# A change to a kernel

A Trainium2 kernel in raw Bass. Each change is traced through the code before it is run; then its result is given, and at the end why.

## The inputs

From the reference program:

~~~python
kernel_name = 'mk_seq_preln_d1_jaxref_r4_13ca23'
~~~

The reference program's inputs, by name, type and shape:

~~~text
L0_attn_x: float32 [8, 512, 256]
L0_attn_wq: float32 [256, 256]
L0_attn_wk: float32 [256, 256]
L0_attn_wv: float32 [256, 256]
L0_attn_wo: float32 [256, 256]
L0_attn_wg1: float32 [256, 128]
L0_attn_wg2: float32 [128, 256]
L0_attn_norm_w: float32 [256]
L0_ffn_centroids: float32 [8, 256]
L0_ffn_ln_g: float32 [8, 256]
L0_ffn_ln_b: float32 [8, 256]
L0_ffn_w1: float32 [8, 1024, 256]
L0_ffn_b1: float32 [8, 1024]
L0_ffn_w2: float32 [8, 256, 1024]
L0_ffn_b2: float32 [8, 256]
~~~

## The kernel

This version passes the check below. Parts that the changes do not touch are left out, as marked.

~~~python
from contextlib import ExitStack
from collections import namedtuple
import numpy as np
import concourse.bass as bass
from concourse import mybir
ALU = mybir.AluOpType
ACT = mybir.ActivationFunctionType
F32 = mybir.dt.float32
BF16 = mybir.dt.bfloat16
F32R = mybir.dt.float32r
I32 = mybir.dt.int32
U8 = mybir.dt.uint8
AX_X = mybir.AxisListType.X
P = 128
EPS = 1e-5
Step = namedtuple("Step", "half par of")
def before(s, n):
    v = s.par - n
    return Step(s.half + v // s.of, v % s.of, s.of)
def number(s):
    return s.half * s.of + s.par
def need(eng, sem, per, s, k):
    base = per * s.par + k + 1
    if not isinstance(s.half, int):
        eng.wait_ge(sem, s.half * (s.of * per) + base)
    elif s.of * per * s.half + base > 1:
        eng.wait_ge(sem, s.of * per * s.half + base)
def start_at_one(eng, sems):
    for s in sems:
        eng.sem_inc(s, 1)
def build_program(nc, x, wq, wk, wv, wo, wg1, wg2, norm_w, centroids_t, ln_g, ln_b, w1_t, b1, w2_t, b2, out):
    NSEQ, T, D = x.shape
    G1 = wg1.shape[1]
    E = b2.shape[0]
    F = w1_t.shape[1] // (E * (D // P))
    TJ = T // P
    DC = D // P
    H = D // P
    NCH = H * TJ
    FC = F // P
    N = NSEQ * T
    NT = N // P
    TILES = NT + E - 1
    TS = TILES + 1
    LEVELS = 7
    HALF = P // 2
# ... lines 47 to 49 left out
    SLOTS = 4
    PAIRS = NCH // 2
    LAST = (TILES - 1) // SLOTS
    assert D == 2 * P and T == 4 * P and G1 == P and NSEQ % 2 == 0 and E == 8
    rows = nc.dram_tensor("routed_rows", (N, RW), F32, kind="Internal").ap()
    ctx = ExitStack()
    with ctx:
        def sb(name, shape, dt):
            return ctx.enter_context(nc.sbuf_tensor(name, shape, dt))
        def sem(name):
# ... lines 60 to 66 stand in the diff
            def __init__(self, at, end):
                self.at, self.end = at, end
            def take(self, n):
                self.at += n
                assert self.at <= self.end, (self.at, self.end)
                return arena[:, self.at - n:self.at]
            def take_rounded(self, name, n):
                self.take(n)
                return nc.alloc_sbuf_tensor_at(name, [P, n], F32R, offset=arena_at + 4 * (self.at - n))[:, :]
# ... lines 76 to 94 left out
        lay = Layout(PHASE1_AB, ARENA)
# ... lines 96 to 98 left out
        x1 = lay.take(TJ * D)
        xn2 = lay.take(TJ * D)
        xn2_t = lay.take(DC * T)
        row_sb = lay.take(TJ * RW + 4)[:, 0:TJ * RW]
        wo_sb = lay.take(DC * D)
# ... lines 104 to 119 stand in the diff
        is_max = lay2.take(WIDE)
        first = lay2.take(NT)
        onehot = lay2.take(WIDE)
        count_e = lay2.take(WIDE)
        cum_e = lay2.take(WIDE)
        place = is_max
        slot = lay2.take(NT)
        slot_i = lay2.take(NT).bitcast(I32)
        hi_i = lay2.take(NT).bitcast(I32)
        lo_i = lay2.take(NT).bitcast(I32)
        hi_f = lay2.take(NT)
        lo_f = lay2.take(NT)
        small = lay2.take(12 * E)
        ntile_i = lay2.take(2 * E).bitcast(I32)
        ge_f = lay2.take(TS * E)
        texp_f = lay2.take(TS)
# ... lines 136 to 148 stand in the diff
        b_col = sb("b_col", [P, E * DC], F32)
        b1_col = sb("b1_col", [P, E * FC], F32)
# ... lines 151 to 157 stand in the diff
        take_idx = sb("take_idx", [P, TS], I32)
        put_idx = sb("put_idx", [P, TS], I32)
        take_now = sb("take_now", [P, SLOTS], I32)
        put_now = sb("put_now", [P, SLOTS], I32)
        aff_best = sb("aff_best", [P, TJ], F32)
        stat = {n: sb(f"{n}_stat", [P, TJ, 6], F32) for n in "xouz"}
        mom = {n: sb(f"{n}_mom", [P, TJ, 2], F32) for n in "xouz"}
        var_eps = {n: sb(f"{n}_vareps", [P, TJ], F32) for n in "xouz"}
        rstd = {n: sb(f"{n}_rstd", [P, TJ], F32) for n in "xouz"}
        shift = {n: sb(f"{n}_shift", [P, TJ], F32) for n in "xouz"}
        bank_a = [ctx.enter_context(nc.psum_tensor(f"bank_a{i}", [P, 512], F32)) for i in range(2)]
        bank_l = [ctx.enter_context(nc.psum_tensor(f"bank_l{i}", [P, 512], F32)) for i in range(2)]
        bank_b = [ctx.enter_context(nc.psum_tensor(f"bank_b{i}", [P, 512], F32)) for i in range(2)]
        bank_c = [ctx.enter_context(nc.psum_tensor(f"bank_c{i}", [P, 512], F32)) for i in range(2)]
        s_x = [sem(f"x_loaded{i}") for i in range(2)]
        s_xres = sem("xres_loaded")
        s_row_out = sem("rows_stored")
# ... lines 175 to 179 left out
        s_w2 = sem("w2_loaded")
        s_b2 = sem("b2_loaded")
        s_const = sem("constants_ready")
# ... lines 183 to 190 left out
        s_xn = sem("xn_ready")
        s_tp = sem("xn_transposed")
        s_xnt = sem("xnt_ready")
        s_kz = sem("kz_done")
        s_k = sem("k_ready")
        s_f = sem("f_ready")
        s_f0 = sem("decay0_ready")
        s_qz = sem("qz_done")
        s_qs = sem("q_sigmoid_ready")
        s_q = sem("q_ready")
        s_g1z = sem("g1z_done")
        s_g1 = sem("g1_ready")
        s_vz = sem("vz_done")
        s_v = sem("v_ready")
        s_gz = sem("gatez_done")
        s_gate = sem("gate_ready")
# ... lines 207 to 210 left out
        s_at0 = sem("attn_diag_set")
        s_lev = sem("level_scores")
        s_up = sem("level_update")
        s_mix = sem("keys_mixed")
        s_pick = sem("level_picked")
        s_k7 = sem("k_transposed")
        s_kt = sem("k_tok_ready")
# ... lines 218 to 221 left out
        s_on = sem("on_ready")
        s_ot = sem("on_transposed")
        s_ont = sem("ont_ready")
        s_y = sem("proj_done")
        s_x1 = sem("x1_ready")
        s_xn2 = sem("xn2_ready")
        s_t2 = sem("xn2_transposed")
        s_xn2t = sem("xn2t_ready")
        s_affz = sem("aff_done")
        s_best = sem("best_ready")
        s_aff = sem("aff_ready")
        s_alpha = sem("alpha_ready")
        s_base = sem("base_ready")
        s_zn = sem("zn_ready")
# ... lines 236 to 239 left out
        s_idx = sem("indices_ready")
        s_take = sem("take_idx_ready")
        s_rows = [sem(f"rows_gathered{i}") for i in range(SLOTS)]
        s_zt = sem("z_transposed")
# ... lines 244 to 254 stand in the diff
        s_put = sem("put_idx_ready")
        s_out = [sem(f"rows_out{i}") for i in range(SLOTS)]
        s_mask = sem("mask_made")
        def tiles(buf, w=D):
# ... lines 259 to 263 left out
        def halves(ap, l):
            return ap.rearrange("p (n two h) -> p n two h", two=2, h=2 ** l)
# ... lines 266 to 268 left out
        def strided(base, at, *dims):
            return bass.AP(base.tensor, base.offset + at, [list(base.ap[0]), *[list(d) for d in dims]])
        K_EVEN, Q_EVEN, Q_ODD, K_ODD = 0, P, 2 * P, 3 * P
        PAIR = 4 * P
        def keys(buf, h=None):
            n = PAIRS if h is None else PAIRS // H
            return strided(buf, 0 if h is None else h * n * PAIR, [PAIR, n], [K_ODD - K_EVEN, 2], [1, P])
# ... lines 276 to 306 left out
        def need_apart(eng, sem, per, s, k):
            need(eng, sem, per, s, k)
            eng.sem_inc(s_held, 1)
# ... lines 310 to 317 left out
        def expert_of(t):
            if isinstance(t.half, int):
                return tile_expert[0:1, number(t):number(t) + 1]
            return tile_expert[0:1, bass.ds(number(t), 1)]
# ... lines 322 to 345 left out
        def exists(t):
            return not isinstance(t.half, int) or number(t) < TILES
        @block.sync
        def _(sp):
            sp.sem_inc(s_row_out, 16)
# ... lines 351 to 354 left out
            def step(a, b, c, nxt):
                if nxt is not None and b is not None:
                    need_apart(sp, s_xn, TJ, b, TJ)
                    sp.dma_start(tiles(x_sb[nxt.par]), seq_rows(x_t, nxt)).then_inc(s_x[nxt.par], 16)
                if b is not None:
                    need_apart(sp, s_x1, 2, b, 0)
                    sp.dma_start(tiles(x_res), seq_rows(x_t, b)).then_inc(s_xres, 16)
                if c is not None:
                    need_apart(sp, s_zn, TJ, c, TJ)
                    need_apart(sp, s_base, 1, c, 1)
                    need_apart(sp, s_alpha, 1, c, 1)
                    sp.dma_start(seq_rows(rows_t, c), tiles(row_sb, RW)).then_inc(s_row_out, 16)
                if a is None and b is not None:
                    need(sp, s_o, 2, b, 2)
                    need(sp, s_og, 2, b, 2)
                    for e in range(E):
                        w = slice(e * FC * D, (e + 1) * FC * D)
                        sp.dma_start(w2_sb[:, w], w2_t[:, w]).then_inc(s_w2, 16)
            pipeline(sp, step)
            need(sp, s_y, 2, Step(NSEQ // 2 - 1, 1, 2), 2)
            sp.wait_ge(s_row_out, 16 * NSEQ + 16)
            sp.dma_start(b2_sb, b2.rearrange("e f -> (e f)").partition_broadcast(P)).then_inc(s_b2, 16)
        @block.gpsimd
        def _(pool):
            start_at_one(pool, [*s_ve.values(), *s_rstd.values(), s_tree, s_qk, s_q0, s_base, s_take, s_put])
            made = 0
            def own(ins):
                nonlocal made
                made += 1
                ins.then_inc(s_setup, 1)
                pool.wait_ge(s_setup, made)
            own(pool.memset(ident[:, :], 0.0))
            own(pool.affine_select(out=ident[:, :], in_=ident[:, :], compare_op=ALU.not_equal, fill=1.0, base=0,
                                   pattern=[[-1, P]], channel_multiplier=1))
            pool.memset(minus_half[:, :], -0.5)
# ... lines 390 to 399 stand in the diff
                for side in range(2):
                    pool.wait_ge(s_setup, made + 1 + side * 2 * LEVELS)
                    for l in range(LEVELS):
                        h = 2 ** l
                        for odd in range(2):
# ... lines 405 to 407 left out
                            pool.affine_select(out=view, in_=view, compare_op=ALU.is_ge, fill=0.0,
                                               base=(1 + odd) * h - 1 if side else -odd * h,
                                               pattern=[[-sign * 2 * h, HALF // h], [0, h]],
                                               channel_multiplier=sign).then_inc(s_setup, 1)
                pool.wait_ge(s_setup, made + 1 + 4 * LEVELS)
                pool.sem_inc(s_mask, 1)
# ... lines 414 to 418 left out
            def step(a, b, c, nxt):
                if c is not None:
                    need(pool, s_on, TJ, c, 0)
                    norm("o", c)
                if a is not None:
                    dec = decay[a.par]
                    need(pool, s_f0, H, a, H)
                    need(pool, s_state, 5, before(a, 2), 5)
                    for l in range(1, LEVELS + 1):
                        if l > 1:
                            need(pool, s_tree, LEVELS, a, l - 1)
                        two = tree(dec, l - 1).rearrange("p (n two) -> p n two", two=2)
                        pool.tensor_tensor(tree(dec, l), two[:, :, 0], two[:, :, 1], ALU.mult).then_inc(s_tree, 1)
                if c is not None:
                    need(pool, s_xn2, TJ, c, 0)
                    norm("u", c)
                if a is not None:
                    need(pool, s_q, H, a, H)
                    need(pool, s_k, H, a, H)
                    need(pool, s_dz, H, a, 0)
                    pool.tensor_tensor(split_chunks(qk), split_chunks(q_raw), keys(kq[a.par]), ALU.mult).then_inc(s_qk, 1)
                    need(pool, s_o, 2, before(a, 2), 2)
                    pool.tensor_tensor(queries(kq[a.par]), q_raw.rearrange("p (m s) -> p m s", s=2 * P),
                                       tree(dec, 0).rearrange("p (m s) -> p m s", s=2 * P), ALU.mult).then_inc(s_q0, 1)
                if nxt is not None:
                    need(pool, s_xn, TJ, nxt, 0)
                    norm("x", nxt)
                if c is not None:
                    need(pool, s_zn, TJ, c, 0)
                    norm("z", c)
                    need(pool, s_xn2, TJ, c, TJ)
                    pool.wait_ge(s_row_out, number(c) * 16 + 16)
                    pool.tensor_tensor(tiles(row_sb, RW)[:, :, D:2 * D], tiles(x1), tiles(xn2), ALU.add).then_inc(s_base, 1)
# ... lines 452 to 457 stand in the diff
                p = t.par
                need(pool, s_yo, 1, before(t, SLOTS), 1)
                pool.tensor_copy(take_now[:, p:p + 1], column(take_idx, t)).then_inc(s_take, 1)
                need_apart(pool, s_take, 1, t, 1)
                pool.indirect_dma_start(out=gathered[p], out_offset=None, in_=rows,
                                        in_offset=bass.IndirectOffsetOnAxis(ap=take_now[:, p:p + 1], axis=0)).then_inc(s_rows[p], 16)
            def scatter(t):
                p = t.par
                if not isinstance(t.half, int) or t.half > 0:
# ... lines 467 to 469 left out
                need_apart(pool, s_yo, 1, t, 1)
                pool.indirect_dma_start(out=out, out_offset=bass.IndirectOffsetOnAxis(ap=put_now[:, p:p + 1], axis=0),
                                        in_=y_out[p], in_offset=None, bounds_check=N - 1, oob_is_err=False).then_inc(s_out[p], 16)
            for p in range(SLOTS):
                gather(Step(0, p, SLOTS))
            def turn(t):
                if exists(before(t, -SLOTS)):
                    gather(before(t, -SLOTS))
                scatter(t)
            rounds(pool, turn)
            for p in range(SLOTS):
# ... lines 481 to 487 stand in the diff
            act.dma_start(wo_sb.rearrange("p (c n) -> p c n", c=DC), wo.rearrange("(c p) n -> p c n", p=P)).then_inc(s_wo_in, 16)
            act.dma_start(norm_col[:, :], norm_w).then_inc(s_wo_in, 16)
            act.dma_start(cent_sb[:, :], centroids_t).then_inc(s_small, 16)
            act.dma_start(g_col[:, :], ln_g).then_inc(s_small, 16)
            act.dma_start(b_col[:, :], ln_b).then_inc(s_small, 16)
            act.dma_start(b1_col[:, :], b1).then_inc(s_small, 16)
            for e in range(E):
                act.dma_start(w1_sb[:, e * DC * F:(e + 1) * DC * F], w1_t[:, e * DC * F:(e + 1) * DC * F]).then_inc(s_w1, 16)
            def copy(dst, src):
                return act.activation(dst, src, ACT.Copy)
            def mix(b, l, h):
                need(act, s_lev, H * LEVELS, b, H * (l - 1) + h + 1 if l > 0 else 0)
                if l == 0:
                    need(act, s_k, H, b, h + 1)
                for odd in range(2):
                    if l > 0:
                        need(act, s_up, 2 * H * LEVELS, b, 2 * (H * (l - 1) + h) + odd + 1)
                    copy(mixed_to(k_mix[l % 2], h, l, odd), mixed_from(kq[b.par], h, l, odd)).then_inc(s_mix, 1)
            def normed(n, dst, src, s, j, done):
                act.activation(dst, tiles(src)[:, j], ACT.Identity, bias=shift[n][:, j:j + 1],
                               scale=rstd[n][:, j:j + 1]).then_inc(done, 1)
            def x_norm(a):
                need(act, s_shift["x"], 1, a, 1)
                need(act, s_tp, DC, a, 0)
                for j in range(TJ):
                    normed("x", tiles(xn)[:, j], x_sb[a.par], a, j, s_xn)
            def xn_copy(a, i):
# ... lines 515 to 517 left out
                copy(xn_t[:, i * T:(i + 1) * T], bank_a[i][:, :]).then_inc(s_xnt, 1)
            def k_sigmoid(a, h):
                need(act, s_kz, H, a, h + 1)
                if h == 0:
                    need(act, s_k7, 1, before(a, 2), 1)
                act.activation(keys(kq[a.par], h), split_chunks(bank_a[h][:, :]), ACT.Sigmoid).then_inc(s_k, 1)
            def one_minus_k(a, h):
                if h == 0:
                    need(act, s_up, 2 * H * LEVELS, before(a, 2), 2 * H * LEVELS)
                need(act, s_k, H, a, h + 1)
                act.activation(split_chunks(tree(decay[a.par], 0)[:, h * T:(h + 1) * T]), keys(kq[a.par], h), ACT.Copy,
                               bias=1.0, scale=-1.0).then_inc(s_f, 1)
            def q_sigmoid(a, h):
# ... lines 531 to 534 left out
                act.activation(q_raw[:, h * T:(h + 1) * T], bank_a[h][:, :], ACT.Sigmoid).then_inc(s_qs, 1)
# ... lines 536 to 538 left out
            def o_copy(c, i):
# ... lines 540 to 542 left out
                copy(o_t[:, i * T:(i + 1) * T], bank_c[i][:, :]).then_inc(s_ont, 1)
            def g1_copy(a):
                need(act, s_g1z, 1, a, 1)
                copy(g1_t, bank_a[0][:, :]).then_inc(s_g1, 1)
            def k_tok_copies(b):
                need(act, s_k7, 1, b, 1)
                need(act, s_kv, 2, b, 0)
                copy(k_tok[:, 0:512], bank_b[0][:, :]).then_inc(s_kt, 1)
                copy(k_tok[:, 512:768], bank_b[1][:, 0:256]).then_inc(s_kt, 1)
# ... lines 552 to 558 left out
            def xn2_copies(c):
                need(act, s_affz, 1, c, 0)
                for i in range(DC):
                    need(act, s_t2, DC, c, i + 1)
                    copy(xn2_t[:, i * T:(i + 1) * T], bank_c[i][:, :]).then_inc(s_xn2t, 1)
            def v_copy(a, i):
# ... lines 565 to 567 left out
                copy(v_sb[a.par][:, i * 512:(i + 1) * 512], bank_a[1 - i][:, :]).then_inc(s_v, 1)
            def gate_sigmoid(a, i):
# ... lines 570 to 572 left out
                act.activation(gate[a.par][:, i * 512:(i + 1) * 512], bank_a[1 - i][:, :], ACT.Sigmoid).then_inc(s_gate, 1)
            def affinities(c):
                need(act, s_affz, 1, c, 1)
                need(act, s_best, 1, c, 1)
                copy(aff_of(c), bank_c[0][:, 0:TJ * E]).then_inc(s_aff, 1)
                act.activation(tiles(row_sb, RW)[:, :, 2 * D], aff_best[:, :], ACT.Sigmoid).then_inc(s_alpha, 1)
            def zn_norm(c):
                need(act, s_shift["z"], 1, c, 1)
                act.wait_ge(s_row_out, number(c) * 16 + 16)
# ... lines 582 to 624 left out
                of(c, affinities)
            x_norm(Step(0, 0, 2))
            pipeline(act, step)
            act.wait_ge(s_small, 64)
            act.wait_ge(s_idx, 3)
# ... lines 630 to 662 stand in the diff
            start_at_one(pe, [s_tp, s_kz, s_qz, s_g1z, s_vz, s_gz, s_dz, s_lev, s_k7, s_kv, s_o, s_ot, s_y, s_t2, s_affz, s_zt, s_h, s_ye])
            def level(b, l, h):
                buf = kq[b.par]
                if l == 0:
                    need(pe, s_q0, 1, b, 1)
                need(pe, s_mix, 2 * H * LEVELS, b, 2 * (H * l + h + 1))
                need(pe, s_pick, 2 * LEVELS, b, 2 * max(l - 1, 0))
                for m in range(h * PAIRS // H, (h + 1) * PAIRS // H):
                    bank = bank_l[l % 2][:, m * P:(m + 1) * P].rearrange("p (two n h) -> p two n h", two=2, h=2 ** l)
                    ins = pe.matmul(bank, k_mix[l % 2][:, m * P:(m + 1) * P], level_queries(buf, m, l), start=True, stop=True)
                ins.then_inc(s_lev, 1)
            def transposes(a, i):
                need(pe, s_xn, TJ, a, TJ)
                need(pe, s_at0, H, a, 0)
                for j in range(TJ):
                    m = pe.transpose(bank_a[i][:, j * P:(j + 1) * P], tiles(xn)[:, j, i * P:(i + 1) * P], ident[:, :])
# ... lines 679 to 682 left out
            def k_proj(a, h, i):
                need(pe, s_xnt, DC, a, max(h, i) + 1)
                m = channels(wk_sb, D, h, bank_a[h], i)
                if i == DC - 1:
                    m.then_inc(s_kz, 1)
            def q_proj(a, h, i):
                need(pe, s_k, H, a, h + 1)
                m = channels(wq_sb, D, h, bank_a[h], i)
                if i == DC - 1:
                    m.then_inc(s_qz, 1)
            def g1_proj(a):
                need(pe, s_q, H, a, 1)
                for i in range(DC):
                    m = channels(wg1_sb, G1, 0, bank_a[0], i)
                m.then_inc(s_g1z, 1)
            def v_proj(a, half):
                if half == 0:
                    need(pe, s_q, H, a, 2)
                else:
                    need(pe, s_g1, 1, a, 1)
                for j in range(2):
                    for i in range(DC):
                        t0 = i * T + (2 * half + j) * P
# ... lines 706 to 708 left out
            def gate_proj(a, half):
                need(pe, s_g1, 1, a, 1)
                need(pe, s_v, 2, a, half + 1)
                for j in range(2):
                    t0 = (2 * half + j) * P
                    m = pe.matmul(bank_a[1 - half][:, j * D:(j + 1) * D], g1_t[:, t0:t0 + P], wg2_sb[:, :], start=True, stop=True)
                m.then_inc(s_gz, 1)
            def diagonal(a, h):
                need(pe, s_qk, 1, a, 1)
                need(pe, s_gate, 2, a, h + 1)
                pe.matmul(bank_a[1 - h][:, :], ones[:, :], qk[:, h * T:(h + 1) * T], start=True, stop=True).then_inc(s_dz, 1)
# ... lines 720 to 740 left out
            def outputs(b, half, between=None):
                need(pe, s_pick, 2 * LEVELS, b, 2 * LEVELS)
                need(pe, s_state, 5, b, 5)
                for c in (2 * half, 2 * half + 1):
                    for h in range(H):
                        dst = bank_b[half][:, c % 2 * D + h * P:c % 2 * D + (h + 1) * P]
                        t0 = h * T + c * P
# ... lines 748 to 767 left out
            def out_proj(c, half, j):
                need(pe, s_ont, DC, c, DC)
                for i in range(DC):
                    t0 = i * T + (2 * half + j) * P
# ... lines 772 to 790 left out
            def step(a, b, c, nxt):
# ... lines 792 to 830 left out
                if a is None:
# ... lines 832 to 840 left out
                if b is not None:
                    outputs(b, 0, None if c is None else lambda n: affinity(c, n))
                of(a, diagonal, 1)
                of(b, outputs, 1)
            pe.wait_ge(s_const, 1)
            pe.wait_ge(s_wqk, 32)
            pe.wait_ge(s_wvg, 48)
            pe.wait_ge(s_wo, DC)
# ... lines 849 to 855 stand in the diff
                for t in range(g * NT // 4, (g + 1) * NT // 4):
                    m = pe.matmul(bank_b[1][:, 0:3 * TS], lo_hot[:, t * P:(t + 1) * P], hi_hot[:, t * 3 * TS:(t + 1) * 3 * TS],
                                  start=(t == 0), stop=(t == NT - 1))
            m.then_inc(s_inv, 1)
            def z_transposes(t):
                p = t.par
                pe.wait_ge(s_rows[p], t.half * 16 + 16)
                need(pe, s_xl, DC, t, 0)
                for i in range(DC):
# ... lines 865 to 892 stand in the diff
            z_transposes(Step(0, 0, SLOTS))
            z_transposes(Step(0, 1, SLOTS))
            up(Step(0, 0, SLOTS))
            pe.wait_ge(s_w2, 16 * E)
            def turn(t):
                if exists(before(t, -1)):
                    up(before(t, -1))
                if exists(before(t, -2)):
                    z_transposes(before(t, -2))
                down(t)
            rounds(pe, turn)
# ... lines 904 to 910 stand in the diff
            def moments(n, s):
                for j in range(TJ):
                    need_apart(dve, s_stat[n], TJ, s, j + 1)
                    dve.bn_aggr(mom[n][:, j, :], stat[n][:, j, :]).then_inc(s_mom[n], 1)
            def stats(n, src, s):
                sums(n, src, range(TJ))
# ... lines 917 to 921 left out
            def x_stats(a):
                dve.wait_ge(s_x[a.par], a.half * 16 + 16)
                stats("x", x_sb[a.par], a)
            def update(b, l, h):
                need(dve, s_lev, H * LEVELS, b, H * l + h + 1)
                if l > 0:
                    need(dve, s_tree, LEVELS, b, l)
                    need(dve, s_up, 2 * H * LEVELS, b, 2 * (H * (l - 1) + h + 1))
                for second in range(2):
                    half = updated(kq[b.par], h, l, second)
                    dve.tensor_tensor(half, half, factor(decay[b.par], h, l, second), ALU.mult).then_inc(s_up, 1)
            def pick(b, l):
                if l == 0:
                    need_apart(dve, s_at0, H, b, H)
                else:
                    need_apart(dve, s_pick, 2 * LEVELS, b, 2 * l)
                for odd in range(2):
                    m0 = (2 * l + odd) * PAIRS * HALF
                    mask = masks[:, m0:m0 + PAIRS * HALF].rearrange("p (m n h) -> p m n h", m=PAIRS, h=2 ** l)
                    scores = bank_l[l % 2][:, :].rearrange("p (m two s) -> p m two s", m=PAIRS, two=2)[:, :, odd, :]
                    dve.copy_predicated(picked(attn_t[b.par], l, odd), mask, scores.rearrange("p m (n h) -> p m n h", h=2 ** l)).then_inc(s_pick, 1)
            def attn_diagonal(a, h):
                need(dve, s_o, 2, before(a, 2), 2)
                need(dve, s_dz, H, a, h + 1)
                dve.tensor_tensor(attn_t[a.par][:, h * T:(h + 1) * T].rearrange("p (n t) -> p n t", t=P),
                                  bank_a[1 - h][:, :].rearrange("p (n t) -> p n t", t=P),
                                  ident[:, :].unsqueeze(1).broadcast_to([P, TJ, P]), ALU.mult).then_inc(s_at0, 1)
            def largest(c):
                need(dve, s_affz, 1, c, 1)
                need(dve, s_alpha, 1, c, 0)
                dve.tensor_reduce(aff_best[:, :], bank_c[0][:, 0:TJ * E].rearrange("p (j e) -> p j e", e=E), AX_X,
                                  ALU.max).then_inc(s_best, 1)
            def decays(a, h):
                need(dve, s_f, H, a, h + 1)
                f = tree(decay[a.par], 0)[:, h * T:(h + 1) * T]
                dve.scalar_tensor_tensor(out=f, in0=f, scalar=0.5, in1=f, op0=ALU.is_equal,
                                         op1=ALU.subtract).then_inc(s_f0, 1)
# ... lines 959 to 962 left out
            def residual(c, half):
                need(dve, s_y, 2, c, half + 1)
                if half == 0:
                    dve.wait_ge(s_xres, number(c) * 16 + 16)
                    need(dve, s_base, 1, c, 0)
                w = slice(half * 512, half * 512 + 512)
                dve.tensor_tensor(x1[:, w], bank_c[half][:, :], x_res[:, w], ALU.add).then_inc(s_x1, 1)
            def states(b):
                need(dve, s_kv, 2, b, 1)
                f7 = tree(decay[b.par], LEVELS)
                dve.tensor_copy(state[:, 0:D], bank_b[0][:, 0:D]).then_inc(s_state, 1)
# ... lines 974 to 1070 left out
            dve.tensor_copy(masks[:, :].rearrange("p (l m s) -> p l m s", m=PAIRS, s=HALF),
                            mask_f.rearrange("p (l s) -> p l s", s=HALF).unsqueeze(2).broadcast_to([P, 2 * LEVELS, PAIRS, HALF])).then_inc(s_mask, 1)
# ... lines 1073 to 1075 left out
            def own(ins):
                nonlocal done
                done += 1
                ins.then_inc(s_r, 1)
                dve.wait_ge(s_r, done)
# ... lines 1081 to 1086 left out
            dve.wait_ge(s_aff, NSEQ + 1)
            dve.wait_ge(s_zn, TJ * NSEQ + 1)
            dve.wait_ge(s_base, NSEQ + 1)
            own(dve.tensor_reduce(aff_max, te(aff[:, :]), AX_X, ALU.max))
            own(dve.tensor_tensor(te(is_max), te(aff[:, :]), over_e(aff_max), ALU.is_equal))
            own(dve.scalar_tensor_tensor(out=te(is_max), in0=te(is_max), scalar=-float(E), in1=over_t(iota_e[:, :]),
                                         op0=ALU.mult, op1=ALU.add))
            own(dve.tensor_reduce(first, te(is_max), AX_X, ALU.min))
            own(dve.scalar_tensor_tensor(out=te(onehot), in0=over_t(iota_e[:, :]), scalar=-float(E), in1=over_e(first),
                                         op0=ALU.add, op1=ALU.is_equal))
            dve.wait_ge(s_rank, 1)
            own(dve.tensor_copy(count_e.rearrange("p (e t) -> p t e", e=E), te(bank_a[1][:, 0:WIDE])))
            own(dve.tensor_tensor_scan(out=cum_e, data0=ones_wide(), data1=count_e, initial=0.0, op0=ALU.mult, op1=ALU.add))
# ... lines 1100 to 1106 left out
            own(dve.tensor_copy(upto, cum_e.rearrange("p (e t) -> p e t", e=E)[:, :, NT - 1]))
            own(dve.tensor_reduce(n_e, count_e.rearrange("p (e t) -> p e t", e=E), AX_X, ALU.add))
            own(dve.tensor_tensor(prior, upto, n_e, ALU.subtract))
            own(dve.tensor_scalar(n_up, n_e, float(P - 1), None, ALU.add))
            own(dve.tensor_copy(ntile_i[:, 0:E], n_up))
            own(dve.tensor_scalar(ntile_i[:, E:2 * E], ntile_i[:, 0:E], 7, None, ALU.arith_shift_right))
            own(dve.tensor_copy(nt_e, ntile_i[:, E:2 * E]))
            own(dve.tensor_tensor_scan(out=t_upto, data0=ones[:, 0:E], data1=nt_e, initial=0.0, op0=ALU.mult, op1=ALU.add))
            own(dve.tensor_tensor(off, t_upto, nt_e, ALU.subtract))
            own(dve.scalar_tensor_tensor(out=off, in0=off, scalar=float(P), in1=prior, op0=ALU.mult, op1=ALU.subtract))
            own(dve.tensor_tensor(cum_e, cum_e, count_e, ALU.subtract))
            own(dve.tensor_tensor(te(place), te(bank_a[0][:, 0:WIDE]), cum_e.rearrange("p (e t) -> p t e", e=E), ALU.add))
            own(dve.tensor_tensor(te(place), te(place), over_t(off), ALU.add))
            own(dve.tensor_tensor(place, place, onehot, ALU.mult))
            own(dve.tensor_reduce(slot, te(place), AX_X, ALU.add))
            own(dve.tensor_copy(slot_i, slot))
            own(dve.tensor_scalar(hi_i, slot_i, 7, None, ALU.arith_shift_right))
            own(dve.tensor_scalar(lo_i, slot_i, P - 1, None, ALU.bitwise_and))
            own(dve.tensor_copy(hi_f, hi_i))
            own(dve.tensor_copy(lo_f, lo_i))
            hot = hi_hot.rearrange("p (t k s) -> p t k s", k=3, s=TS)
            wide = [P, NT, TS]
            dve.tensor_tensor(hot[:, :, 0, :], iota_t[:, :].unsqueeze(1).broadcast_to(wide), hi_f.unsqueeze(2).broadcast_to(wide),
                              ALU.is_equal).then_inc(s_hot, 1)
            dve.wait_ge(s_hot, 1)
# ... lines 1132 to 1141 stand in the diff
                                  t_upto[:, 0:E - 1].unsqueeze(1).broadcast_to([P, TS, E - 1]), ALU.is_ge))
            own(dve.tensor_reduce(texp_f, ge_f[:, 0:TS * (E - 1)].rearrange("p (s e) -> p s e", e=E - 1), AX_X, ALU.add))
            dve.tensor_copy(tile_expert[:, :], texp_f).then_inc(s_idx, 1)
            dve.wait_ge(s_inv, 1)
            own(dve.tensor_copy(slot_f[:, 0:3 * TS], bank_b[1][:, 0:3 * TS]))
            own(dve.scalar_tensor_tensor(out=slot_f[:, 3 * TS:4 * TS], in0=slot_f[:, 2 * TS:3 * TS], scalar=float(P),
                                         in1=slot_f[:, TS:2 * TS], op0=ALU.mult, op1=ALU.add))
            own(dve.tensor_scalar(slot_f[:, 0:TS], slot_f[:, 0:TS], -float(SKIP), float(SKIP), ALU.mult, ALU.add))
            dve.tensor_copy(take_idx[:, :], slot_f[:, 3 * TS:4 * TS]).then_inc(s_idx, 1)
            dve.tensor_tensor(put_idx[:, :], slot_f[:, 0:TS], slot_f[:, 3 * TS:4 * TS], ALU.add).then_inc(s_idx, 1)
            dve.wait_ge(s_idx, 3)
# ... lines 1153 to 1177 stand in the diff
                need(dve, s_ye, 1, t, 1)
                need(dve, s_yo, 1, t, 0)
                dve.tensor_tensor(y_sb, bank_c[p % 2][:, 0:D], b2_sb[:, bass.ds(e * D, D)], ALU.add).then_inc(s_yb, 1)
                need(dve, s_yb, 1, t, 1)
                if not isinstance(t.half, int) or t.half > 0:
                    dve.wait_ge(s_out[p], t.half * 16)
# ... lines 1184 to 1205 stand in the diff
    def columns(a):
        n, d = a.shape
        return a.reshape(n, d // P, P).transpose(2, 0, 1).reshape(P, -1)
    def odd_reversed(a):
# ... lines 1210 to 1212 left out
    E, F, D = g["ffn_w1"].shape
    arrays = {
# ... lines 1215 to 1218 left out
        "w1": g["ffn_w1"].reshape(E, F, D // P, P).transpose(3, 0, 2, 1).reshape(P, -1),
        "b1": columns(g["ffn_b1"]),
        "w2": g["ffn_w2"].reshape(E, D, F // P, P).transpose(3, 0, 2, 1).reshape(P, -1),
# ... lines 1222 to 1231 left out
~~~

## The check

Each version is built for the chip and then run in the instruction-level simulator with its race detector on. The run must end, and the outputs must be finite and agree with the reference within bounds. A version can fail by a data race, a semaphore race, a deadlock, NaN or inf, wrong values, a read of memory that it has not written, or a refusal by the build. The simulator fills memory that was never written with NaN and refuses most reads of bytes that still belong to an earlier tile.

## Change 1, to the kernel above

~~~diff
--- before.py
+++ after.py
@@ -60,7 +60,7 @@
             return ctx.enter_context(nc.semaphore(name))
         w1_sb = sb("w1_sb", [P, E * DC * F], F32)
         PHASE1_AB = 24576
-        ARENA = 33408
+        ARENA = 33808
         arena_at = nc.sbuf_base
         arena = sb("arena", [P, ARENA], F32)
         class Layout:
@@ -104,16 +104,14 @@
         mask_f = xn2[:, 0:LEVELS * 2 * HALF]
         lay3 = Layout(0, PHASE1_AB)
         w2_sb = lay3.take(E * FC * D)
-        w1_high = [lay3.take_rounded(f"w1_high{i}", DC * F) for i in range(2)]
-        w1_low = [lay3.take_rounded(f"w1_low{i}", DC * F) for i in range(2)]
+        w2_high = [lay3.take_rounded(f"w2_high{i}", FC * D) for i in range(2)]
+        w2_low = [lay3.take_rounded(f"w2_low{i}", FC * D) for i in range(2)]
         lay3 = Layout(PHASE1_AB, ARENA)
         gathered = [lay3.take(RW + 3)[:, 0:RW] for _ in range(SLOTS)]
-        xl_t = lay3.take(DC * P)
-        xl_high = [lay3.take_rounded(f"xl_high{i}", DC * P) for i in range(2)]
-        xl_low = [lay3.take_rounded(f"xl_low{i}", DC * P) for i in range(2)]
         h_sb = lay3.take(F)
-        h_t = lay3.take(F)
-        y_sb = lay3.take(D)
+        h_high = lay3.take_rounded("h_high", F)
+        h_low = lay3.take_rounded("h_low", F)
+        w1_now = lay3.take(DC * F)
         lay2 = Layout(PHASE1_AB, ARENA)
         WIDE = NT * E
         aff_max = lay2.take(NT)
@@ -136,13 +134,17 @@
         slot_f = lay2.take(4 * TS)
         lo_hot = lay2.take(NT * P // 2).bitcast(BF16)
         hi_hot = lay2.take(NT * 3 * TS // 2).bitcast(BF16)
+        iota_r = lay2.take(P)
         k_mix = [sb(f"k_mix{i}", [P, PAIRS * P], F32)[:, :] for i in range(2)]
-        y_out = [k_mix[i // 2][:, i % 2 * D:(i % 2 + 1) * D] for i in range(SLOTS)]
         b2_sb = Layout(max(lay2.at, lay3.at), ARENA).take(E * D)
         ident = sb("ident", [P, P], F32)
         ones = sb("ones", [P, P], F32)
-        below = sb("below", [P, P], F32)
         masks = sb("masks", [P, LEVELS * NCH * HALF], U8)
+        y_out = [k_mix[i // 2][:, i % 2 * D:(i % 2 + 1) * D] for i in range(SLOTS)]
+        over_masks = masks[:, :].bitcast(F32)
+        xl_t = [over_masks[:, i * DC * P:(i + 1) * DC * P] for i in range(2)]
+        y_sb = over_masks[:, 2 * DC * P:2 * DC * P + D]
+        below = over_masks[:, 2 * DC * P + D:2 * DC * P + D + P]
         norm_col = sb("norm_col", [P, DC], F32)
         cent_sb = sb("cent_sb", [P, DC * E], F32)
         g_col = sb("g_col", [P, E * DC], F32)
@@ -151,7 +153,6 @@
         aff = sb("aff", [P, NT * E], F32)
         iota_e = sb("iota_e", [P, E], F32)
         iota_t = sb("iota_t", [P, TS], F32)
-        iota_r = sb("iota_r", [P, P], F32)
         iota_p = sb("iota_p", [P, 1], F32)
         minus_half = sb("minus_half", [P, TJ], F32)
         tile_expert = sb("tile_expert", [P, TS], I32)
@@ -244,11 +245,11 @@
         s_xl = sem("xl_ready")
         s_h = sem("h_done")
         s_hb = sem("h_biased")
-        s_wh = sem("w1_high_ready")
-        s_wl = sem("w1_low_ready")
-        s_xh = sem("xl_high_ready")
-        s_xlow = sem("xl_low_ready")
-        s_hr = sem("h_relu")
+        s_now = sem("w1_now_ready")
+        s_wh = sem("w2_high_ready")
+        s_wl = sem("w2_low_ready")
+        s_hl = sem("h_low_ready")
+        s_hr = sem("h_high_ready")
         s_ye = sem("y_done")
         s_yb = sem("y_biased")
         s_yo = sem("y_ready")
@@ -390,10 +391,7 @@
             own(pool.memset(ones[:, :], 1.0))
             pool.iota(iota_e[:, :], pattern=[[1, E]], base=0, channel_multiplier=0, allow_small_or_imprecise_dtypes=True)
             pool.iota(iota_t[:, :], pattern=[[1, TS]], base=0, channel_multiplier=0, allow_small_or_imprecise_dtypes=True)
-            pool.iota(iota_r[:, :], pattern=[[1, P]], base=0, channel_multiplier=0, allow_small_or_imprecise_dtypes=True)
             own(pool.iota(iota_p[:, :], pattern=[[0, 1]], base=0, channel_multiplier=1, allow_small_or_imprecise_dtypes=True))
-            own(pool.affine_select(out=below[:, :], in_=ones[:, :], compare_op=ALU.is_gt, fill=0.0, base=0,
-                                   pattern=[[1, P]], channel_multiplier=-1))
             pool.sem_inc(s_const, 1)
             def make_masks():
                 pool.memset(mask_f, 1.0).then_inc(s_setup, 1)
@@ -452,6 +450,12 @@
             norm("x", Step(0, 0, 2))
             make_masks()
             pipeline(pool, step)
+            pool.wait_ge(s_aff, NSEQ + 1)
+            made += 1 + 4 * LEVELS
+            own(pool.iota(iota_r, pattern=[[1, P]], base=0, channel_multiplier=0, allow_small_or_imprecise_dtypes=True))
+            own(pool.affine_select(out=below, in_=ones[:, :], compare_op=ALU.is_gt, fill=0.0, base=0,
+                                   pattern=[[1, P]], channel_multiplier=-1))
+            pool.sem_inc(s_const, 1)
             pool.wait_ge(s_row_out, 16 * NSEQ + 16)
             pool.wait_ge(s_idx, 3)
             def gather(t):
@@ -481,7 +485,7 @@
                 pool.wait_ge(s_out[p], 16 * ((TILES - p + SLOTS - 1) // SLOTS))
         @block.scalar
         def _(act):
-            start_at_one(act, [s_mix, s_xn, s_f, s_on, s_xnt, s_k, s_qs, s_g1, s_v, s_gate, s_kt, s_ont, s_xn2, s_xn2t, s_aff, s_alpha, s_zn, s_xl, s_wh, s_xh, s_hr])
+            start_at_one(act, [s_mix, s_xn, s_f, s_on, s_xnt, s_k, s_qs, s_g1, s_v, s_gate, s_kt, s_ont, s_xn2, s_xn2t, s_aff, s_alpha, s_zn, s_xl, s_now, s_wh, s_hr])
             act.dma_start(wg1_sb.rearrange("p (c n) -> p c n", c=DC), wg1.rearrange("(c p) n -> p c n", p=P)).then_inc(s_wvg, 16)
             act.dma_start(wv_sb.rearrange("p (c n) -> p c n", c=DC), wv.rearrange("(c p) n -> p c n", p=P)).then_inc(s_wvg, 16)
             act.dma_start(wg2_sb, wg2).then_inc(s_wvg, 16)
@@ -630,33 +634,51 @@
             def gains(t):
                 e = act.value_load(expert_of(t), min_val=0, max_val=E - 1)
                 need(act, s_zt, 1, t, 1)
-                need(act, s_xlow, 1, t, 0)
-                for i in range(DC):
-                    act.activation(xl_t[:, i * P:(i + 1) * P], bank_b[0][:, i * P:(i + 1) * P], ACT.Identity,
-                                   bias=b_col[:, bass.ds(e * DC + i, 1)], scale=g_col[:, bass.ds(e * DC + i, 1)]).then_inc(s_xl, 1)
-                need(act, s_xl, DC, t, DC)
-                need(act, s_h, 2, before(t, 2), 2)
-                copy(xl_high[t.par % 2], xl_t).then_inc(s_xh, 1)
-            def weights(t):
-                e = act.value_load(expert_of(t), min_val=0, max_val=E - 1)
                 need(act, s_h, 2, before(t, 2), 2)
                 for i in range(DC):
-                    copy(w1_high[t.par % 2][:, i * F:(i + 1) * F], w1_sb[:, bass.ds(e * (DC * F) + i * F, F)]).then_inc(s_wh, 1)
+                    act.activation(xl_t[t.par % 2][:, i * P:(i + 1) * P], bank_b[0][:, i * P:(i + 1) * P], ACT.Identity,
+                                   bias=b_col[:, bass.ds(e * DC + i, 1)], scale=g_col[:, bass.ds(e * DC + i, 1)]).then_inc(s_xl, 1)
+            def copy_w1(t, n):
+                e = act.value_load(expert_of(t), min_val=0, max_val=E - 1)
+                need(act, s_h, 2, before(t, 1), n + 1)
+                w = slice(n * F // 2, (n + 1) * F // 2)
+                src = w1_sb[:, bass.ds(e * (DC * F), DC * F)].rearrange("p (c f) -> p c f", c=DC)
+                copy(w1_now.rearrange("p (c f) -> p c f", c=DC)[:, :, w], src[:, :, w]).then_inc(s_now, 1)
+            def high_w2(t, n):
+                e = act.value_load(expert_of(t), min_val=0, max_val=E - 1)
+                need(act, s_ye, 1, before(t, 2), 1)
+                w = FC * D // 2
+                copy(w2_high[t.par % 2][:, n * w:(n + 1) * w], w2_sb[:, bass.ds(e * (FC * D) + n * w, w)]).then_inc(s_wh, 1)
             def relu(t):
                 need(act, s_ye, 1, t, 0)
                 for i in range(2):
                     need(act, s_hb, 2, t, i + 1)
                     w = slice(i * F // 2, (i + 1) * F // 2)
-                    act.activation(h_t[:, w], h_sb[:, w], ACT.Relu).then_inc(s_hr, 1)
+                    act.activation(h_high[:, w], h_sb[:, w], ACT.Relu).then_inc(s_hr, 1)
             def turn(t):
                 relu(t)
-                if exists(before(t, -2)):
-                    weights(before(t, -2))
-                    gains(before(t, -2))
+                one = before(t, -1) if exists(before(t, -1)) else None
+                two = before(t, -2) if exists(before(t, -2)) else None
+                if one is not None:
+                    high_w2(one, 0)
+                if two is not None:
+                    copy_w1(two, 0)
+                if one is not None:
+                    high_w2(one, 1)
+                if two is not None:
+                    gains(two)
+                    copy_w1(two, 1)
             act.wait_ge(s_w1, 16 * E)
-            for i in range(2):
-                weights(Step(0, i, SLOTS))
-                gains(Step(0, i, SLOTS))
+            act.wait_ge(s_w2, 16 * E)
+            t0, t1 = Step(0, 0, SLOTS), Step(0, 1, SLOTS)
+            for n in range(2):
+                copy_w1(t0, n)
+            gains(t0)
+            gains(t1)
+            for n in range(2):
+                high_w2(t0, n)
+            for n in range(2):
+                copy_w1(t1, n)
             rounds(act, turn)
         @block.tensor
         def _(pe):
@@ -849,7 +871,8 @@
             pe.wait_ge(s_small, 64)
             pipeline(pe, step)
             pe.wait_ge(s_r, 5)
-            pe.matmul(bank_a[0][:, 0:WIDE], below[:, :], onehot, start=True, stop=True)
+            pe.wait_ge(s_const, 2)
+            pe.matmul(bank_a[0][:, 0:WIDE], below, onehot, start=True, stop=True)
             pe.matmul(bank_a[1][:, 0:WIDE], ones[:, :], onehot, start=True, stop=True).then_inc(s_rank, 1)
             for g in range(4):
                 pe.wait_ge(s_hot, g + 4)
@@ -865,28 +888,28 @@
                     m = pe.transpose(bank_b[0][:, i * P:(i + 1) * P], gathered[p][:, i * P:(i + 1) * P], ident[:, :])
                 m.then_inc(s_zt, 1)
             def up(t):
-                need(pe, s_xh, 1, t, 1)
-                need(pe, s_wh, DC, t, DC)
-                need(pe, s_xlow, 1, t, 1)
-                need(pe, s_wl, DC, t, DC)
+                need(pe, s_xl, DC, t, DC)
                 need(pe, s_hb, 2, t, 0)
-                p = t.par % 2
                 for k in range(FC):
+                    if k % 4 == 0:
+                        need(pe, s_now, 2, t, k // 4 + 1)
                     for i in range(DC):
-                        for w, xl in ((w1_low, xl_high), (w1_high, xl_low), (w1_high, xl_high)):
-                            m = pe.matmul(bank_a[k // 4][:, k % 4 * P:(k % 4 + 1) * P], w[p][:, i * F + k * P:i * F + (k + 1) * P],
-                                          xl[p][:, i * P:(i + 1) * P], start=(i == 0 and w is w1_low),
-                                          stop=(i == DC - 1 and xl is xl_high and w is w1_high))
+                        m = pe.matmul(bank_a[k // 4][:, k % 4 * P:(k % 4 + 1) * P], w1_now[:, i * F + k * P:i * F + (k + 1) * P],
+                                      xl_t[t.par % 2][:, i * P:(i + 1) * P], start=(i == 0), stop=(i == DC - 1))
                     if k % 4 == 3:
                         m.then_inc(s_h, 1)
             def down(t):
-                e = pe.value_load(expert_of(t), min_val=0, max_val=E - 1)
+                p = t.par % 2
                 need(pe, s_yb, 1, before(t, 2), 1)
                 for k in range(FC):
                     if k % 4 == 0:
                         need(pe, s_hr, 2, t, k // 4 + 1)
-                    m = pe.matmul(bank_c[t.par % 2][:, 0:D], h_t[:, k * P:(k + 1) * P],
-                                  w2_sb[:, bass.ds(e * (FC * D) + k * D, D)], start=(k == 0), stop=(k == FC - 1))
+                        need(pe, s_hl, 2, t, k // 4 + 1)
+                        need(pe, s_wh, 2, t, k // 4 + 1)
+                        need(pe, s_wl, 2, t, k // 4 + 1)
+                    for n, (h, w) in enumerate(((h_low, w2_high), (h_high, w2_low), (h_high, w2_high))):
+                        m = pe.matmul(bank_c[p][:, 0:D], h[:, k * P:(k + 1) * P], w[p][:, k * D:(k + 1) * D],
+                                      start=(k == 0 and n == 0), stop=(k == FC - 1 and n == 2))
                 m.then_inc(s_ye, 1)
             pe.wait_ge(s_idx, 3)
             pe.wait_ge(s_w1, 16 * E)
@@ -904,7 +927,7 @@
         @block.vector
         def _(dve):
             start_at_one(dve, [*s_stat.values(), *s_mom.values(), *s_shift.values(), s_f0, s_q, s_up, s_pick, s_state, s_og,
-                               s_x1, s_at0, s_best, s_hb, s_wl, s_xlow, s_yb, s_yo])
+                               s_x1, s_at0, s_best, s_hb, s_wl, s_hl, s_yb, s_yo])
             def sums(n, src, js):
                 for j in js:
                     dve.bn_stats(stat[n][:, j, :], tiles(src)[:, j]).then_inc(s_stat[n], 1)
@@ -1132,10 +1155,11 @@
             dve.tensor_scalar(hot[:, :, 1, :], hot[:, :, 0, :], iota_p[:, 0:1], None, ALU.mult).then_inc(s_hot, 1)
             dve.tensor_tensor(hot[:, :, 2, :], hot[:, :, 0, :], iota_t[:, 0:NT].unsqueeze(2).broadcast_to(wide),
                               ALU.mult).then_inc(s_hot, 1)
+            dve.wait_ge(s_const, 2)
             lo3 = lo_hot.rearrange("p (t r) -> p t r", r=P)
             for g in range(4):
                 n = NT // 4
-                dve.tensor_tensor(lo3[:, g * n:(g + 1) * n], iota_r[:, :].unsqueeze(1).broadcast_to([P, n, P]),
+                dve.tensor_tensor(lo3[:, g * n:(g + 1) * n], iota_r.unsqueeze(1).broadcast_to([P, n, P]),
                                   lo_f[:, g * n:(g + 1) * n].unsqueeze(2).broadcast_to([P, n, P]), ALU.is_equal).then_inc(s_hot, 1)
             own(dve.tensor_tensor(ge_f[:, 0:TS * (E - 1)].rearrange("p (s e) -> p s e", e=E - 1),
                                   iota_t[:, :].unsqueeze(2).broadcast_to([P, TS, E - 1]),
@@ -1153,25 +1177,25 @@
             dve.wait_ge(s_b2, 16)
             def bias_h(t, n):
                 e = dve.value_load(expert_of(t), min_val=0, max_val=E - 1)
-                if n == 0:
-                    need(dve, s_hr, 2, t, 0)
+                need(dve, s_hl, 2, t, 0)
                 need(dve, s_h, 2, t, n + 1)
                 b = b1_col[:, bass.ds(e * FC + n * FC // 2, FC // 2)]
                 dve.tensor_tensor(h_sb[:, n * 512:(n + 1) * 512].rearrange("p (k t) -> p k t", t=P),
                                   bank_a[n][:, :].rearrange("p (k t) -> p k t", t=P),
                                   b.unsqueeze(2).broadcast_to([P, FC // 2, P]), ALU.add).then_inc(s_hb, 1)
-            def low_weights(t, i):
+            def low_h(t):
+                for n in range(2):
+                    need(dve, s_hr, 2, t, n + 1)
+                    w = slice(n * F // 2, (n + 1) * F // 2)
+                    dve.scalar_tensor_tensor(out=h_low[:, w], in0=h_sb[:, w], scalar=0.0, in1=h_high[:, w],
+                                             op0=ALU.max, op1=ALU.subtract).then_inc(s_hl, 1)
+            def low_w2(t, n):
                 e = dve.value_load(expert_of(t), min_val=0, max_val=E - 1)
-                if i == 0:
-                    need(dve, s_h, 2, before(t, 2), 2)
-                need(dve, s_wh, DC, t, i + 1)
-                w = slice(i * F, (i + 1) * F)
-                dve.tensor_tensor(w1_low[t.par % 2][:, w], w1_sb[:, bass.ds(e * (DC * F) + i * F, F)], w1_high[t.par % 2][:, w],
-                                  ALU.subtract).then_inc(s_wl, 1)
-            def low_x(t):
-                need(dve, s_h, 2, before(t, 2), 2)
-                need(dve, s_xh, 1, t, 1)
-                dve.tensor_tensor(xl_low[t.par % 2], xl_t, xl_high[t.par % 2], ALU.subtract).then_inc(s_xlow, 1)
+                need(dve, s_ye, 1, before(t, 2), 1)
+                need(dve, s_wh, 2, t, n + 1)
+                w = FC * D // 2
+                dve.tensor_tensor(w2_low[t.par % 2][:, n * w:(n + 1) * w], w2_sb[:, bass.ds(e * (FC * D) + n * w, w)],
+                                  w2_high[t.par % 2][:, n * w:(n + 1) * w], ALU.subtract).then_inc(s_wl, 1)
             def finish(t):
                 p = t.par
                 e = dve.value_load(expert_of(t), min_val=0, max_val=E - 1)
@@ -1184,22 +1208,22 @@
                 dve.scalar_tensor_tensor(out=y_out[p], in0=y_sb, scalar=gathered[p][:, 2 * D:2 * D + 1],
                                          in1=gathered[p][:, D:2 * D], op0=ALU.mult, op1=ALU.add).then_inc(s_yo, 1)
             def turn(t):
-                ahead = before(t, -2) if exists(before(t, -2)) else None
-                for n in range(2):
-                    if exists(before(t, -1)):
-                        bias_h(before(t, -1), n)
-                    if ahead is not None:
-                        low_weights(ahead, n)
-                if ahead is not None:
-                    low_x(ahead)
-                finish(t)
-            for p in range(2):
-                for i in range(DC):
-                    low_weights(Step(0, p, SLOTS), i)
-                low_x(Step(0, p, SLOTS))
+                one = before(t, -1) if exists(before(t, -1)) else None
+                low_h(t)
+                if one is not None:
+                    bias_h(one, 0)
+                if not isinstance(t.half, int) or number(t) > 0:
+                    finish(before(t, 1))
+                if one is not None:
+                    bias_h(one, 1)
+                    for n in range(2):
+                        low_w2(one, n)
             for n in range(2):
                 bias_h(Step(0, 0, SLOTS), n)
+            for n in range(2):
+                low_w2(Step(0, 0, SLOTS), n)
             rounds(dve, turn)
+            finish(Step(LAST, (TILES - 1) % SLOTS, SLOTS))
 def kernel(**inputs):
     import concourse.bacc as bacc
     from concourse.bass_utils import run_bass_kernel_spmd
~~~

### Trace

1. Hunks in order.
- ARENA grows from 33408 to 33808 floats.
- lay3 drops the w1 splits and takes w2_high/w2_low (two each) in the low part. In the high part it takes gathered, h_sb, h_high, h_low and w1_now.
- iota_r goes to the end of lay2. xl_t[0..1], y_sb and below become float views of masks.
- Semaphores: s_now and s_hl are new; s_wh and s_wl now count w2 halves; s_hr counts h_high; s_xh and s_xlow go.
- Pool builds iota_r and below after its pipeline, then raises s_const a second time.
- ACT: gains, copy_w1, high_w2, relu and a new prologue.
- PE: wait s_const 2, plain fp32 up from w1_now, three-term down.
- DVE: low_h, low_w2, bias_h, and finish one turn late with a final call.

2. Sizes. D=256, TJ=4, H=DC=2, NCH=8, PAIRS=4, HALF=64. FC=8 and F=1024 fit `k // 4` over two banks.
- masks is 7\*8\*64 = 3584 bytes = 896 floats. The views take 256+256+256+128 = 896, an exact fit.
- lay3 low: w2_sb 16384 + 4\*2048 = 24576 = PHASE1_AB, exact.
- lay3 high with RW=513: 4\*516 + 3\*1024 + 2048 = 7184. Then b2_sb takes 2048, giving 9232 = 33808 − 24576, exact.
- lay2 with NT=32, TS=40: 40\*32 + 112 + 13\*40 + 2048 + 1920 = 5880, plus iota_r = 6008 < 7184. NT=40 would give over 7184 and break the exact fit.

3. Total SBUF bytes per partition: arena 135232, w1_sb 65536, k_mix 4096, ident and ones 1024, masks 3584, aff 1024. The columns, iotas, index and statistic tensors come to roughly 1900, or about 2200 with small tensors padded to 32 bytes. That is about 212,700. The Trainium skill's SBUF page gives about 208 KiB usable, 212,992. It fits narrowly.

4. Does below overwrite live masks? Pool writes it after `pool.wait_ge(s_aff, NSEQ + 1)`. s_aff starts at 1 and rises once per sequence, so this is the last affinity copy. That copy follows the last s_affz, which lies downstream of out_proj and of outputs, where `need(pe, s_pick, 2 * LEVELS, b, 2 * LEVELS)` stands. Every copy_predicated read is finished.

5. What did iota_r's bytes, offsets 5880 to 6008, hold in phase 1? Lines 96 to 98 are left out, so the neighbour cannot be read off directly. The DVE routing code writes lay2 up to 5880 after waiting s_aff, s_zn and s_base, with no printed wait for the row stores. That is consistent with xn2_t lying at this spot and row_sb beyond it. xn2_t is read by the affinity matmuls, which s_aff covers. No printed line shows a conflict.

6. s_setup count: make_masks raises it by 1 + 2\*2\*7 = 29, and `made += 1 + 4 * LEVELS` adds 29. Each later own then waits for its own increment exactly. The removed below was an own inside the earlier count, so `made` shrank with it. s_const reaches 2 only after both are complete. PE and DVE both wait for 2 before reading below and iota_r. The earlier waits for 1 are met by the first increment, and the second comes from the same engine later.

7. Can the later Pool work deadlock? ACT's affinities need PE and DVE phase-one work only, and DVE's `wait_ge(s_const, 2)` comes after that work. No cycle.

8. When does w1_now overwrite iota_r and the hot tables? ACT waits `act.wait_ge(s_idx, 3)`. The three increments are tile_expert, take_idx and put_idx; the last two follow s_inv. All reads of hi_hot, lo_hot, iota_r and slot_f are over.

9. b2_sb moves up to 7184..9232. The sync queue waits the last s_y (wo_sb read) and the last s_row_out (row_sb stored) before that DMA. Closed.

10. Run the prologue. ACT does copy_w1(0), gains(0), gains(1), high_w2(0), then copy_w1(1,0) waiting s_h ≥ 2. PE: z(0); z(1) waits s_xl ≥ 3, given by gains(0); up(0) raises s_h to 2 and 3. DVE: bias_h(0), then low_w2(0) behind s_wh. Nothing circular.

11. Turn 0. PE up(1) needs s_hb ≥ 3 (both biases of tile 0) and s_now ≥ 4 and 5. z(2) needs s_xl ≥ 5. down(0) needs s_hr, s_hl, s_wh and s_wl of tile 0. ACT relu(0), high_w2(1,0), copy_w1(2,0) waiting up(1)'s first half. DVE low_h(0) precedes bias_h(1,0), whose s_hl wait of 3 is already met. All proceed.

12. Is half n of w1_now what up reads? copy_w1 fills f in [512n, 512n+512) for both c, and up reads i\*F + k\*P for k in 4n..4n+3. The overwrite for t waits s_h of t−1 at n+1, raised at k=3 or 7. Correct.

13. Reuse hazards in a middle trip:
- h_high: relu(t) waits s_ye for t−1.
- h_low: low_h(t) waits s_hr(t), hence that s_ye.
- h_sb: bias_h(t) waits both s_hl of t−1, and low_h had waited both s_hr, so relu's read is done too.
- xl_t[p] waits s_h of t−2. w2_high and w2_low wait s_ye of t−2.
- bank_a waits s_hb; bank_c waits s_yb of t−2. TensorE and DVE are on different banks meanwhile.

14. Does late finish stall Pool? gather(t+4) waits s_yo(t), produced in DVE turn t+1 after bias_h(t+2,0). That needs up(t+2), so gather(t+2), so s_yo(t−2). Progress holds. For par 0 in the loop, before(t,1) gives half−1, par 3; its s_out wait is (half−1)\*16, for y_out[3]'s previous scatter. The last tile, 38, has LAST=9 and par 2, and the closing call finishes it once.

15. Operands: h and w2 parts are all F32R, written by ACT or DVE with that type. up uses fp32 on both sides. h_low = max(h,0) − h_high is the right remainder. start is set only at k=0, n=0, stop at k=7, n=2. No legality problem shows.

16. Nothing found fails. The riskiest access is Pool's early write into phase-one bytes (iota_r, below), which `pool.wait_ge(s_aff, NSEQ + 1)` closes. The remaining doubt is the narrow space total and the unseen layout lines. The forecast is a pass.

Verdict before the run: it passes the check (chance of passing: 80 in 100).

### Result

The version failed with a data race.

~~~text
RaceCondition: Single-core race (core 0)
WRITE(arena) without proper synchronization with prior op READ(arena) that updates rows_stored to 144, but this WRITE only waited on rows_stored >= 128. The prior op is SDMA packets on HWDGE queue of SP (qSPDynamicHW) engines 0,1,2,3,4,5,6,7,8,9,10,11,12,13,14,15 (#33 on engine 0).
Prior Instruction I-210 :  SP DMACopy out=[dt.float32@routed_rows_set+1838592:[[513, 128], [65664, 4], [1, 513]]] in=[dt.float32@arena_set+30720:[[33808, 128], [513, 4], [1, 513]]] queue=qSPDynamicHW mode=Copy oob_is_err=True cce_op=AluOpType.bypass single_packet=False ant_dge_precooked=True  update:S[rows_stored]+=16
Current Instruction I-2142 : ACT Activation out=[dt.float32@arena_set+29712:[[33808, 128], [1024, 2], [1, 512]]] in=[dt.float32@w1_sb_set:R[Activation_tmp_2140][[16384, 128], [1024, 2], [1, 512]], 0, 1, 0] func=ActivationFunctionType.Copy  update:S[w1_now_ready]++1
~~~

## Trying a fix

The message sets ACT's copy_w1, writing w1_now at 29712, against the last row store, still reading row_sb at 30720. After the four gathered takes, h_sb, h_high and h_low, w1_now covers 29712 to 31760, inside row_sb's first floats. The change's w1_now take set this off: the removed buffers ended at 30224. The SP store reaches 16 * 8 + 16 = 144, while ACT's newest wait, zn_norm of sequence 7, is 7 * 16 + 16 = 128. s_idx orders DVE's routing, not that store. ACT needs the full count before copy_w1(t0, 0). Its prologue is the place, since every later w1_now write follows there. h_sb, h_high and h_low end below 30720; gathers and b2_sb already wait for 144.

~~~diff
--- before.py
+++ after.py
@@ -671,4 +671,5 @@
             act.wait_ge(s_w1, 16 * E)
             act.wait_ge(s_w2, 16 * E)
+            act.wait_ge(s_row_out, 16 * NSEQ + 16)
             t0, t1 = Step(0, 0, SLOTS), Step(0, 1, SLOTS)
             for n in range(2):
~~~

The final count of s_row_out includes every packet of all eight stores, so row_sb is read out before w1_now is written. ACT has issued all phase-one work by then, and SP's last store depends on nothing in ACT's prologue, so no cycle arises. No later increment of s_row_out exists and no space is added. The remaining risk is a second fault in the new loop or in left-out lines; none shows. Chance of passing: 88 in 100.

The patched version passed the check.

The run confirms that the missing order on the last row store was the only fault the check had to show; the patched version was not run on a chip. The patch cures it and keeps the whole change. The calls that it newly holds back are `copy_w1(t0, 0)` and `copy_w1(t0, 1)`, which write the shared bytes. `gains(t0)` already came after the store through `s_zt`, PE's wait on `s_rows` and Pool's wait for 144 before its gathers, and everything after it on ScalarE follows. DVE could instead take the wait before its last `s_idx` increment, which ACT waits for; that was not run.

## Why change 1 failed

The deciding rule is in the Trainium skill's DMA page: once the full completion count has arrived a DMA has finished with its bytes, and a lower count does not show it. Before the change, placement alone protected the store from ScalarE's first weight copies. A chip has no order here either: a late store would send expert weights into `routed_rows`, though the long routing phase makes that unlikely; not run.

The trace in hindsight. Step 8 went wrong. It asked only when `w1_now` "overwrite[s] iota_r and the hot tables", and took `act.wait_ge(s_idx, 3)` as enough. The phase-one buffer under `w1_now` was never compared with it. Step 5 had placed `row_sb` beyond `xn2_t`, and step 9 checked its store for the sync queue's `b2_sb` only.

The print all but sufficed. The printed takes before `row_sb` total 3072 floats, and with `wo_sb` after it the old ARENA caps its start at 6264 in the high part. `w1_now` spans 5136..7184 there, so any start above 3084 overlaps; only a start from 3072 to 3084, with almost nothing taken in the left-out lines 96 to 98, would not.

Step 16 was also wrong to call `iota_r` and `below` the riskiest access: `iota_r` ends at 30584, short of `row_sb`. The sizes in step 2 hold.

To carry over. When a reused arena's layout grows or shifts, intersect each new buffer with every earlier-phase buffer under it, and check that each write is ordered after the full count of any DMA still reading those bytes. The order may come from the writing engine's own wait or from its wait on work that another engine does after such a wait. A wait in another queue that the writer does not depend on gives it no order.
